# A change to a kernel

A Trainium2 kernel in Tile for eight cores. Each change is traced through the code before it is run; then its result is given, and at the end why.

## The inputs

From the reference program:

~~~python
kernel_name = 'mk_adj_preln_d2_adj_r2_7ee320'
~~~

The reference program's inputs, by name, type and shape, before any split over the cores:

~~~text
x: bfloat16 [8192, 128]
adj: bfloat16 [8192, 8192]
L0_gnn_W: bfloat16 [128, 128]
L0_gnn_b: bfloat16 [128]
L1_gnn_gcn_w: bfloat16 [128, 128]
L1_gnn_gcn_b: bfloat16 [128]
L1_gnn_ln_g: bfloat16 [128]
L1_gnn_ln_b: bfloat16 [128]
L1_gnn_w_in: bfloat16 [128, 512]
L1_gnn_conv_w: bfloat16 [256, 4]
L1_gnn_conv_b: bfloat16 [256]
L1_gnn_w_xp: bfloat16 [256, 40]
L1_gnn_w_dt: bfloat16 [8, 256]
L1_gnn_b_dt: bfloat16 [256]
L1_gnn_A_log: bfloat16 [256, 16]
L1_gnn_D_skip: bfloat16 [256]
L1_gnn_w_out: bfloat16 [256, 128]
~~~

## The kernel

This version passes the check below.

~~~python
from collections import deque
import numpy as np
import concourse.bass as bass
import concourse.tile as tile
from concourse import mybir
from concourse.masks import make_identity
BF = mybir.dt.bfloat16
F32 = mybir.dt.float32
AF = mybir.ActivationFunctionType
ALU = mybir.AluOpType
PSUM = bass.MemoryType.PSUM
def input_shard_spec():
    return {}
def kernel(tc, ins, outs):
    nc = tc.nc
    V, S, G, T = nc.vector, nc.scalar, nc.gpsimd, nc.tensor
    x, adj, out = ins["x"], ins["adj"], outs[0]
    W0, b0 = ins["L0_gnn_W"], ins["L0_gnn_b"]
    gcn_w, gcn_b = ins["L1_gnn_gcn_w"], ins["L1_gnn_gcn_b"]
    ln_g, ln_b = ins["L1_gnn_ln_g"], ins["L1_gnn_ln_b"]
    w_in, conv_w, conv_b = ins["L1_gnn_w_in"], ins["L1_gnn_conv_w"], ins["L1_gnn_conv_b"]
    w_xp, w_dt, b_dt = ins["L1_gnn_w_xp"], ins["L1_gnn_w_dt"], ins["L1_gnn_b_dt"]
    A_log, D_skip, w_out = ins["L1_gnn_A_log"], ins["L1_gnn_D_skip"], ins["L1_gnn_w_out"]
    S.preload_act_table_set("natural_log_exp_and_others")
    pid = nc.sync.partition_id()
    waves = [[0], [1], [2, 3], [4, 5], [6, 7]]
    pairs = [[0, 1], [2, 3], [4, 5], [6, 7]]
    NW = len(waves)
    wof = {b: (w, j) for w, bl in enumerate(waves) for j, b in enumerate(bl)}
    NB = [len(bl) for bl in waves]
    rv = [nc.dram_tensor(f"rv{b}", [4, 16, 8, 128], BF, kind="Internal") for b in range(8)]
    bcr = [nc.dram_tensor(f"bcr{b}", [32, 8, 128], BF, kind="Internal") for b in range(8)]
    oall = [nc.dram_tensor(f"oall{b}", [8, 128, 128], BF, kind="Internal") for b in range(8)]
    mask_c = nc.inline_tensor(np.array([[0.0]] + [[1.0]] * 7, np.float32))
    per = tc.alloc_tile_pool(name="per", bufs=1)
    big = tc.alloc_tile_pool(name="big", bufs=1)
    BB = 64 * 128 * 2
    adjT = [big.tile([128, 64, NB[w] * 128], BF, name=f"adjT{w}", offset=waves[w][0] * BB) for w in range(NW)]
    haloT = per.tile([128, 64, 24], BF, name="haloT")
    h2all = per.tile([128, 8, 1024], BF, name="h2all")
    x1 = per.tile([128, 8, 128], F32, name="x1")
    ident = per.tile([128, 128], BF, name="ident")
    identf = per.tile([128, 128], F32, name="identf")
    yr = [per.tile([128, 2, 128], BF, name=f"yr{b}") for b in range(8)]
    drecv = [y[0:8, :, :].rearrange("p h t -> p (h t)").bitcast(F32) for y in yr]
    epsc = per.tile([128, 2], F32, name="epsc")
    WT = per.tile([128, 128], BF, name="WT")
    gw = per.tile([128, 128], BF, name="gw")
    b0bc = per.tile([128, 128], BF, name="b0bc")
    Wk = per.tile([128, 4, 256], BF, name="Wk")
    wz = per.tile([128, 256], BF, name="wz")
    wbc = per.tile([128, 2, 32], BF, name="wbc")
    wo = per.tile([128, 2, 128], BF, name="wo")
    vec = per.tile([128, 14], F32, name="vec")
    vb = per.tile([128, 9], BF, name="vb")
    Asc = per.tile([128, 4], F32, name="Asc")
    mask = per.tile([128, 1], F32, name="mask")
    selY = per.tile([128, 32], BF, name="selY")
    Cm = per.tile([128, 128], BF, name="Cm")
    J1 = per.tile([128, 128], BF, name="J1")
    dinv_own = per.tile([128, 8], F32, name="dinv_own")
    dinv = per.tile([128, 8, 8], F32, name="dinv")
    rr = per.tile([128, 8], F32, name="rr")
    h3h = per.tile([128, 24], BF, name="h3h")
    W2 = per.tile([128, 2, 256], BF, name="W2")
    mb = per.tile([128, 1], F32, name="mb")
    SO = 7 * BB
    wnat = big.tile([128, 128], BF, name="wnat", offset=SO)
    wxc = big.tile([128, 256], BF, name="wxc", offset=SO + 256)
    cwb = big.tile([128, 1024], BF, name="cwb", offset=SO + 768)
    wxp = big.tile([128, 2, 40], BF, name="wxp", offset=SO + 3072)
    wdt = big.tile([8, 256], BF, name="wdt", offset=SO + 3328)
    wxT = big.tile([8, 2, 128], BF, name="wxT", offset=SO + 3840)
    av = big.tile([128, 4], BF, name="av", offset=SO + 2816)
    ae = big.tile([128, 4], F32, name="ae", offset=SO + 2848)
    gb, gv, bv = vec[:, 0:1], vec[:, 1:2], vec[:, 2:3]
    cb, ncb, zb, nzb, bdt, Dk = vec[:, 3:5], vec[:, 5:7], vec[:, 7:9], vec[:, 9:11], vec[:, 11:13], vb[:, 5:7]
    hp = tc.alloc_tile_pool(name="hp", bufs=1)
    hall = hp.tile([128, 8, 1024], BF, name="hall")
    xo = hp.tile([128, 8, 128], BF, name="xo")
    h0 = hp.tile([128, 8, 128], BF, name="h0")
    shared = [hall[:], h2all[:]] + [y[:] for y in yr]
    shared += [t[:, :, :, :] for t in rv] + [t[:, :, :] for t in bcr] + [t[:, :, :] for t in oall]
    with tc.collective(replica_groups=[list(range(8))], shared_outs=shared, sems=16 + 4 * 8) as cc, tc.manual_schedule():
        sems = list(cc.sems)
        make_identity(nc, ident[:])
        make_identity(nc, identf[:])
        V.memset(epsc[:, 0:1], 1e-5)
        V.memset(epsc[:, 1:2], 1e-9)
        V.memset(J1[:], 1.0 / 128)
        G.tensor_tensor(Cm[:], ident[:], J1[:], op=ALU.subtract)
        idv = ident[:].rearrange("p (g d) -> p g d", g=4)
        G.tensor_add(selY[:], idv[:, 0, :], idv[:, 1, :])
        G.tensor_add(selY[:], selY[:], idv[:, 2, :])
        G.tensor_add(selY[:], selY[:], idv[:, 3, :])
        with tc.tile_pool(name="warm", bufs=1, space=PSUM) as wps:
            wt_ = wps.tile([128, 128], BF, name="wt_")
            for _ in range(40):
                T.transpose(wt_[:], ident[:], ident[:])
        def rstd(dst, src, eps):
            S.activation(dst, src, AF.Ln, bias=epsc[:, 0:1] if eps == 1e-5 else epsc[:, 1:2])
            S.activation(dst, dst, AF.Exp, scale=-0.5)
        lp = tc.alloc_tile_pool(name="ln0", bufs=1)
        xv = x[:, :].rearrange("(b c p) m -> c p b m", c=8, p=128)
        st0 = lp.tile([128, 8, 6], F32, name="st0")
        mv0 = lp.tile([128, 8, 2], F32, name="mv0")
        def layer0_norm(p):
            bs = (2 * p, 2 * p + 1)
            pr = slice(2 * p, 2 * p + 2)
            for b in bs:
                V.bn_stats(out=st0[:, b, :], in_=xo[:, b, :])
            for b in bs:
                V.bn_aggr(out=mv0[:, b, :], in_=st0[:, b, :])
            for b in bs:
                V.tensor_scalar(h0[:, b, :], xo[:, b, :], mv0[:, b, 0:1], 0.0, op0=ALU.subtract, op1=ALU.max)
            S.activation(rr[:, pr], mv0[:, pr, 1], AF.Ln, bias=epsc[:, 0:1])
            S.activation(rr[:, pr], rr[:, pr], AF.Copy, scale=-0.5)
        def send_h0(p):
            sl = slice(p * 256, p * 256 + 256)
            sm_ = sems[0] if p == 0 else sems[12 + p]
            inc = cc.remote_dma_broadcast_einops(hall[:, :, sl], h0[:, 2 * p:2 * p + 2, :].rearrange("p b f -> p (b f)"),
                                                 remote_sem=sm_, repeat="R p c -> S p R c")
            cc.wait_inc(sm_, inc, acquire=[hall[:, :, sl]])
        Av = A_log[:, :].rearrange("(h s p) (g i) -> s h g p i", h=2, s=8, g=4)
        small = deque([
            (wnat[:], W0[:, :]),
            (cwb[:], conv_w[:, :].rearrange("c k -> (c k)").unsqueeze(0).to_broadcast([128, 1024])),
            (wxc[:], w_in[:, 0:256]),
            (wxp[:], w_xp[:, :].rearrange("(h p) c -> p h c", h=2)),
            (wdt[:], w_dt[:, :]),
            (vb[:, 2:3], ln_b[:].unsqueeze(1)),
            (wz[:], w_in[:, 256:512]),
            (vb[:, 3:5], conv_b[:].rearrange("(h p) -> p h", h=2)),
            (vb[:, 0:1], gcn_b[:].unsqueeze(1)),
            (vb[:, 1:2], ln_g[:].unsqueeze(1)),
            (vb[:, 7:9], b_dt[:].rearrange("(h p) -> p h", h=2)),
        ] + [(av[g * 32 + h * 16:g * 32 + h * 16 + 16, :], Av[bass.ds(pid, 1), h, g, :, :].rearrange("s p i -> (s p) i"))
             for g in range(4) for h in range(2)] + [
            (mask[:], mask_c[bass.ds(pid, 1), :].to_broadcast([128, 1])),
            (b0bc[:], b0[:].unsqueeze(0).to_broadcast([128, 128])),
            (gw[:], gcn_w[:, :]),
            (vb[:, 5:7], D_skip[:].rearrange("(h p) -> p h", h=2)),
            (wo[:], w_out[:, :].rearrange("(h p) c -> p h c", h=2)),
        ])
        def load_small():
            if small:
                o, i = small.popleft()
                nc.sync.dma_start(out=o, in_=i)
        def setup_t(ps):
            T.transpose(ps[:, 0:64].bitcast(BF), wnat[:], ident[:])
            for h in range(2):
                T.transpose(ps[0:8, 64 + h * 64:128 + h * 64].bitcast(BF), wxp[:, h, 0:8], ident[:])
            V.tensor_copy(WT[:], ps[:, 0:64].bitcast(BF))
            V.tensor_copy(wxT[:].rearrange("p h c -> p (h c)"), ps[0:8, 64:192].bitcast(BF))
        def setup_wk(k):
            cwv = cwb[:].rearrange("p (c k) -> p k c", k=4)
            G.tensor_tensor(Wk[:, k, :], wxc[:], cwv[:, k, :], op=ALU.mult)
        def setup_wbc():
            for h in range(2):
                for w in range(2):
                    G.tensor_copy(wbc[:, h, :].rearrange("p (g w i) -> p w g i", g=4, w=2)[:, w, :, :],
                                  wxp[:, h, 8 + 16 * w:24 + 16 * w].rearrange("p (g i) -> p g i", g=4))
        def setup_w2(ps):
            for h in range(2):
                T.matmul(ps[:, h * 256:h * 256 + 256], lhsT=wxT[:, h, :], rhs=wdt[:], start=True, stop=True)
            V.tensor_copy(W2[:].rearrange("p h c -> p (h c)"), ps[:])
        def setup_vec():
            V.tensor_copy(vec[:, 0:3], vb[:, 0:3])
            V.tensor_copy(bdt, vb[:, 7:9])
            S.activation(ae[:], av[:], AF.Exp)
            V.tensor_scalar(Asc[:], ae[:], -1.0, 0.0, op0=ALU.mult, op1=ALU.add)
            V.tensor_scalar(mb[:], mask[:], -1.0, bv, op0=ALU.add, op1=ALU.mult)
        def setup_bias(ps):
            lb = vb[:, 2:3]
            for h in range(2):
                for tap in range(4):
                    T.matmul(ps[:, h:h + 1], lhsT=Wk[:, tap, h * 128:(h + 1) * 128], rhs=lb, start=(tap == 0), stop=(tap == 3))
            for h in range(2):
                T.matmul(ps[:, 2 + h:3 + h], lhsT=wz[:, h * 128:(h + 1) * 128], rhs=lb, start=True, stop=True)
            V.tensor_tensor(cb, ps[:, 0:2], vb[:, 3:5], op=ALU.add)
            V.tensor_copy(zb, ps[:, 2:4])
            V.tensor_scalar(ncb, cb, -1.0, 0.0, op0=ALU.mult, op1=ALU.add)
            V.tensor_scalar(nzb, zb, -1.0, 0.0, op0=ALU.mult, op1=ALU.add)
        adv = adj[:, :].rearrange("(b c p) m -> c b p m", c=8, p=128)
        adh = adj[:, :].rearrange("(a q) m -> a q m", q=128)
        acc0 = tc.alloc_tile_pool(name="acc0", bufs=1, space=PSUM)
        a0A = acc0.tile([128, 4, 128], F32, name="a0A")
        a0B = acc0.tile([128, 2, 128], F32, name="a0B")
        a0C = acc0.tile([128, 2, 128], F32, name="a0C")
        a0 = [a0A[:, 0:2, :], a0A[:, 2:4, :], a0B[:], a0C[:]]
        npool = tc.alloc_tile_pool(name="nat", bufs=5)
        sm = tc.alloc_tile_pool(name="sm", bufs=2)
        tps = tc.alloc_tile_pool(name="tp", bufs=2, space=PSUM)
        dps = tc.alloc_tile_pool(name="dps", bufs=1, space=PSUM)
        def hblk(c, b):
            return hall[:, c, b * 128:(b + 1) * 128]
        def arhs(q, b):
            w, j = wof[b]
            return adjT[w][:, q, j * 128:(j + 1) * 128]
        started = set()
        def mm0(s, p):
            bank = (0, 0, 0, 0, 1, 1, 2, 2)[p]
            first = bank not in started
            started.add(bank)
            for c in range(8):
                T.matmul(a0[p // 2][:, p % 2, :], lhsT=hblk(c, s), rhs=arhs(s * 8 + c, p), start=first and c == 0,
                         stop=(s == 7 and c == 7), skip_group_check=True)
        pend = deque()
        def drain(n):
            while pend and n > 0:
                mm0(*pend.popleft())
                n -= 1
        dsums = {}
        def load(b, kc):
            nt = npool.tile([128, 2048], BF, name="nt")
            cs = slice(kc * 2048, kc * 2048 + 2048)
            nc.sync.dma_start(out=nt[:], in_=adv[bass.ds(pid, 1), b, :, cs].rearrange("a p m -> (a p) m"))
            return nt
        hnat = big.tile([24, 8192], BF, name="hnat", offset=6 * BB)
        def load_halo():
            nc.sync.dma_start(out=hnat[0:3, :], in_=adh[bass.ds((pid + 63) % 64, 1), 125:128, :].rearrange("a p m -> (a p) m"))
            nc.sync.dma_start(out=hnat[3:24, :], in_=adh[bass.ds(pid + 7, 7, step=8), 125:128, :])
        jkA = h2all[:, 0:2, :].rearrange("p c f -> p (c f)")
        jkD = h2all[:, 2:4, :].rearrange("p c f -> p (c f)")
        def degree(b, kc, nt):
            if kc == 0:
                dsums[b] = sm.tile([128, 5], F32, name="dp")
            dp = dsums[b]
            if kc == 3:
                V.tensor_scalar(jkD[:, 0:1280], nt[:, 0:1280], 1.0, 0.0, op0=ALU.mult, op1=ALU.add, accum_out=dp[:, 3:4])
                S.activation(jkA[:, 0:768], nt[:, 1280:2048], AF.Copy, accum_out=dp[:, 4:5])
            elif kc < 2:
                G.tensor_tensor(h2all[:, 4 + kc, :], nt[:, 0:1024], nt[:, 1024:2048], op=ALU.add)
            else:
                S.activation(jkA, nt[:], AF.Copy, accum_out=dp[:, kc:kc + 1])
            if kc in (1, 2):
                S.activation(jkA[:, 0:1024], h2all[:, 3 + kc, :], AF.Copy, accum_out=dp[:, kc - 1:kc])
        pts = {}
        def transp(b, kc, nt):
            pt = tps.tile([128, 16, 128], BF, name="pt")
            pts[b, kc] = pt
            rows = 128 if b < 8 else 24
            for c in range(16):
                o = c * 128 + (kc * 2048 if b == 8 else 0)
                T.transpose(pt[:, c, 0:rows], nt[0:rows, o:o + 128], ident[0:rows, 0:rows])
        def evac(b, kc):
            pt = pts.pop((b, kc))
            qs = slice(kc * 16, kc * 16 + 16)
            if b < 8:
                w, j = wof[b]
                V.tensor_copy(adjT[w][:, qs, j * 128:(j + 1) * 128], pt[:])
            else:
                V.tensor_copy(haloT[:, qs, :], pt[:, :, 0:24])
        def sum_d(b):
            dsum = sm.tile([128, 1], F32, name="dsum")
            V.tensor_reduce(out=dsum[:], in_=dsums[b][:], op=ALU.add, axis=mybir.AxisListType.X)
            S.activation(dsum[:], dsum[:], AF.Ln, bias=epsc[:, 1:2])
            rss[b] = sm.tile([128, 1], F32, name="rs")
            S.activation(rss[b][:], dsum[:], AF.Exp, scale=-0.5, bias=rr[:, b:b + 1])
            S.activation(dinv_own[:, b:b + 1], dsum[:], AF.Exp, scale=-0.5)
        rss = {}
        drt = {}
        def send_pe(b):
            drt[b] = dps.tile([128, 512], F32, name="dr")
            T.matmul(drt[b][0:1, 0:128], lhsT=rss[b][:], rhs=identf[:], start=True, stop=True)
        def send_d(b):
            dsend = sm.tile([1, 128], F32, name="dsend")
            V.tensor_copy(dsend[:], drt.pop(b)[0:1, 0:128])
            inc = cc.remote_dma_broadcast_einops(drecv[b], dsend[:], remote_sem=sems[1 + b],
                                                 repeat="R p c -> S (R p) c")
            cc.wait_inc(sems[1 + b], inc, acquire=[drecv[b]])
        def recv_pe(b):
            drt[b] = dps.tile([128, 512], F32, name="dr")
            T.transpose(drt[b][:, 128:136], drecv[b], identf[0:8, 0:8])
        def recv_d(b):
            V.tensor_copy(dinv[:, b, :], drt.pop(b)[:, 128:136])
            if b == 7:
                for c in range(8):
                    V.tensor_scalar(hblk(c, b), hblk(c, b), dinv[:, b, c:c + 1], 0.0, op0=ALU.mult, op1=ALU.add)
            else:
                hb = hall[:, :, b * 128:(b + 1) * 128]
                G.tensor_tensor(hb, hb, dinv[:, b, :].unsqueeze(2).to_broadcast([128, 8, 128]), op=ALU.mult)
        known, loaded = [], []
        def know(b):
            known.append(b)
            for p in loaded:
                pend.append((b, p))
        def have(b):
            loaded.append(b)
            for k in known:
                pend.append((k, b))
        nts = {}
        order = [(b, kc) for b in range(8) for kc in range(4)]
        nload = 0
        def load_upto(n):
            nonlocal nload
            while nload < min(n, 32):
                nts[order[nload]] = load(*order[nload])
                nload += 1
        load_upto(2)
        nc.sync.dma_start(out=xo[:], in_=xv[bass.ds(pid, 1)].rearrange("c p b m -> (c p) b m"))
        load_upto(5)
        for t, (b, kc) in enumerate(order):
            load_upto(t + 1)
            nt = nts.pop((b, kc))
            degree(b, kc, nt)
            transp(b, kc, nt)
            drain(1 + (t % 2))
            if kc == 1 and b > 0:
                send_pe(b - 1)
            if kc == 0 and b > 1:
                recv_pe(b - 2)
            evac(b, kc)
            if t < 4:
                layer0_norm(t)
            if t == 0:
                send_h0(0)
            if kc == 0 and b > 0:
                sum_d(b - 1)
            if kc == 1 and b > 0:
                send_d(b - 1)
            if kc == 0 and b > 1:
                recv_d(b - 2)
            if kc == 3:
                have(b)
            if kc == 2 and b > 1:
                know(b - 2)
            if t in (6, 13, 20):
                send_h0({6: 1, 13: 2, 20: 3}[t])
            load_upto(t + 6)
            if t >= 4:
                load_small()
            if t in (10, 12, 14):
                load_small()
            if t == 7:
                load_halo()
            if t in (14, 16, 18, 20):
                transp(8, t // 2 - 7, hnat)
                evac(8, t // 2 - 7)
            if t == 11:
                setup_t(dps.tile([128, 512], F32, name="dr"))
            if t in (11, 13, 15, 17):
                setup_wk((t - 11) // 2)
            if t == 19:
                setup_wbc()
            if t == 15:
                setup_w2(dps.tile([128, 512], F32, name="dr"))
            if t == 22:
                setup_bias(dps.tile([128, 512], F32, name="dr"))
            if t == 23:
                setup_vec()
        while small:
            load_small()
        sum_d(7)
        rest = sorted(pend, key=lambda sp: sp[1])
        pend.clear()
        pend.extend(rest)
        drain(1)
        recv_pe(6)
        recv_d(6)
        drain(2)
        send_pe(7)
        send_d(7)
        know(6)
        rest = sorted(pend, key=lambda sp: sp[1])
        pend.clear()
        pend.extend(rest)
        drain(max(8, len([1 for sp in pend if sp[1] < 6])))
        recv_pe(7)
        recv_d(7)
        st = lp.tile([128, 8, 6], F32, name="st1")
        mv = lp.tile([128, 8, 2], F32, name="mv1")
        h2 = h0
        def epi_copy(p):
            s0 = sm.tile([128, 2, 128], BF, name="s0")
            S.activation(s0[:], a0[p], AF.Copy)
            return s0
        def epi(p, s0):
            bs = (2 * p, 2 * p + 1)
            po = tps.tile([128, 2, 128], F32, name="po", tag="pt")
            for i in range(2):
                T.matmul(po[:, i, :], lhsT=s0[:, i, :], rhs=WT[:], start=True, stop=True)
            tmp = sm.tile([128, 2, 128], F32, name="tmp")
            for i, b in enumerate(bs):
                V.scalar_tensor_tensor(tmp[:, i, :], po[:, i, :], dinv_own[:, b:b + 1], b0bc[:], op0=ALU.mult, op1=ALU.add)
            for i, b in enumerate(bs):
                V.scalar_tensor_tensor(x1[:, b, :], tmp[:, i, :], 0.0, xo[:, b, :], op0=ALU.max, op1=ALU.add)
            for b in bs:
                V.bn_stats(out=st[:, b, :], in_=x1[:, b, :])
            for b in bs:
                V.bn_aggr(out=mv[:, b, :], in_=st[:, b, :])
            pr = slice(2 * p, 2 * p + 2)
            rstd(mv[:, pr, 1], mv[:, pr, 1], 1e-5)
            for b in bs:
                V.tensor_scalar(h2[:, b, :], x1[:, b, :], mv[:, b, 0:1], 0.0, op0=ALU.subtract, op1=ALU.max)
            for b in bs:
                S.activation(h2[:, b, :], h2[:, b, :], AF.Copy, scale=mv[:, b, 1:2])
            sl = slice(p * 256, p * 256 + 256)
            inc = cc.remote_dma_broadcast_einops(h2all[:, :, sl], h2[:, pr, :].rearrange("p b f -> p (b f)"),
                                                 remote_sem=sems[9 + p], repeat="R p c -> S p R c")
            cc.wait_inc(sems[9 + p], inc, acquire=[h2all[:, :, sl]])
        drain(len([1 for sp in pend if sp[1] < 6]))
        for p in range(3):
            mm0(7, 2 * p)
            mm0(7, 2 * p + 1)
            sA = epi_copy(p)
            drain(3)
            epi(p, sA)
        drain(100)
        mm0(7, 6)
        mm0(7, 7)
        epi(3, epi_copy(3))
        for pool in (dps, tps, sm, npool, acc0, lp, hp):
            pool.release()
        fr = tc.alloc_tile_pool(name="fr", bufs=1, reuse_waits="tile")
        keep = tc.alloc_tile_pool(name="keep", bufs=1, reuse_waits="tile")
        sc = tc.alloc_tile_pool(name="sc", bufs=2, reuse_waits="tile")
        ps = tc.alloc_tile_pool(name="ps1", bufs=1, space=PSUM, reuse_waits="tile")
        uD, sz = {}, {}
        def front(w):
            bl, nb_ = waves[w], NB[w]
            n = nb_ * 128
            m = n + 24 if w == 0 else n
            a1 = ps.tile([128, 256], F32, name="a1")
            if w == 0:
                a1h = ps.tile([128, 256], F32, name="a1h", tag="H", bufs=2)
            for q in range(64):
                b, c = q // 8, q % 8
                T.matmul(a1[:, 0:n], lhsT=h2all[:, c, b * 128:(b + 1) * 128], rhs=adjT[w][:, q, :],
                         start=(q == 0), stop=(q == 63))
                if w == 0:
                    T.matmul(a1h[:, 0:24], lhsT=h2all[:, c, b * 128:(b + 1) * 128], rhs=haloT[:, q, :],
                             start=(q == 0), stop=(q == 63))
                if w >= 2 and q % 16 == 15 and q < 63:
                    yield
            yield
            s1 = fr.tile([128, 256], BF, name="s1")
            S.activation(s1[:, 0:n], a1[:, 0:n], AF.Copy)
            if w == 0:
                S.activation(s1[:, n:m], a1h[:, 0:24], AF.Copy)
            hps = ps.tile([128, 256], F32, name="hps", tag="H", bufs=2)
            T.matmul(hps[:, 0:m], lhsT=gw[:], rhs=s1[:, 0:m], start=True, stop=True)
            hr = fr.tile([128, 256], BF, name="hr")
            S.activation(hr[:, 0:m], hps[:, 0:m], AF.Relu, bias=gb)
            cen = ps.tile([128, 256], F32, name="cen", tag="H", bufs=2)
            T.matmul(cen[:, 0:m], lhsT=Cm[:], rhs=hr[:, 0:m], start=True, stop=True)
            sq = fr.tile([128, 256], BF, name="sq")
            S.activation(sq[:, 0:m], cen[:, 0:m], AF.Square)
            var = ps.tile([128, 256], F32, name="var", tag="H", bufs=2)
            T.matmul(var[:, 0:m], lhsT=J1[:], rhs=sq[:, 0:m], start=True, stop=True)
            rs = fr.tile([128, 256], F32, name="rs")
            rstd(rs[:, 0:m], var[:, 0:m], 1e-5)
            yield
            h3 = fr.tile([128, 2, 131], BF, name="h3")
            V.scalar_tensor_tensor(h3[:, 0:nb_, 3:131], cen[:, 0:n].rearrange("p (j t) -> p j t", t=128), gv,
                                   rs[:, 0:n].rearrange("p (j t) -> p j t", t=128), op0=ALU.mult, op1=ALU.mult)
            if w == 0:
                V.scalar_tensor_tensor(h3h[:], cen[:, n:m], gv, rs[:, n:m], op0=ALU.mult, op1=ALU.mult)
                V.tensor_scalar(h3h[:, 0:3], h3h[:, 0:3], mask[:, 0:1], mb[:, 0:1], op0=ALU.mult, op1=ALU.add)
            V.tensor_copy(h3[:, 0:nb_, 0:3], h3h[:, bl[0] * 3:bl[0] * 3 + nb_ * 3].rearrange("p (j r) -> p j r", r=3))
            xc = ps.tile([128, 2, 2, 128], F32, name="xc")
            zp = ps.tile([128, 2, 2, 128], F32, name="zp")
            for h in range(2):
                for j in range(nb_):
                    for tap in range(4):
                        T.matmul(xc[:, h, j, :], lhsT=Wk[:, tap, h * 128:(h + 1) * 128], rhs=h3[:, j, tap:tap + 128],
                                 start=(tap == 0), stop=(tap == 3))
            e1 = fr.tile([128, 2, 2, 128], F32, name="e1")
            e1v = e1[:, :, 0:nb_, :]
            for h in range(2):
                S.activation(e1[:, h, 0:nb_, :], xc[:, h, 0:nb_, :], AF.Exp, scale=-1.0, bias=ncb[:, h:h + 1])
            S.activation(e1v, e1v, AF.Ln, bias=1.0)
            S.activation(e1v, e1v, AF.Exp, scale=-1.0)
            for h in range(2):
                T.matmul(zp[:, h, 0:nb_, :], lhsT=wz[:, h * 128:(h + 1) * 128], rhs=h3[:, 0:nb_, 3:131], start=True, stop=True)
            yield
            u = fr.tile([128, 2, 2, 128], BF, name="u")
            for h in range(2):
                V.scalar_tensor_tensor(u[:, h, 0:nb_, :], xc[:, h, 0:nb_, :], cb[:, h:h + 1], e1[:, h, 0:nb_, :],
                                       op0=ALU.add, op1=ALU.mult)
            dtp = ps.tile([128, 2, 256], F32, name="dtp", tag="D")
            for j in range(2):
                for h in range(2):
                    T.matmul(dtp[:, j, 0:n], lhsT=W2[:, h, j * 128:(j + 1) * 128], rhs=u[:, h, 0:nb_, :], start=(h == 0), stop=(h == 1))
            dbc = ps.tile([32, 256], F32, name="dbc", tag="H", bufs=2)
            for h in range(2):
                T.matmul(dbc[:, 0:n], lhsT=wbc[:, h, :], rhs=u[:, h, 0:nb_, :], start=(h == 0), stop=(h == 1))
            ab = fr.tile([128, 2, 256], F32, name="ab")
            rl = fr.tile([128, 2, 256], F32, name="rl", tag="e1")
            for h in range(2):
                S.activation(ab[:, h, 0:n], dtp[:, h, 0:n], AF.Abs, bias=bdt[:, h:h + 1])
            S.activation(ab[:, :, 0:n], ab[:, :, 0:n], AF.Exp, scale=-1.0)
            S.activation(ab[:, :, 0:n], ab[:, :, 0:n], AF.Ln, bias=1.0)
            bcs = fr.tile([32, 2, 128], BF, name="bcs")
            S.activation(bcs[:, 0:nb_, :], dbc[:, 0:n].rearrange("p (j t) -> p j t", t=128), AF.Copy)
            for j, b in enumerate(bl):
                sm_ = sems[17 + 4 * b]
                inc = cc.remote_dma_broadcast_einops(bcr[b][:, :, :], bcs[:, j, :], remote_sem=sm_, repeat="R p t -> S p R t")
                cc.wait_inc(sm_, inc, acquire=[bcr[b][:, :, :]])
            yield
            for h in range(2):
                V.tensor_scalar(rl[:, h, 0:n], dtp[:, h, 0:n], bdt[:, h:h + 1], 0.0, op0=ALU.add, op1=ALU.max)
            dtw = fr.tile([128, 4, 2, 128], BF, name="dtw")
            V.tensor_tensor(dtw[:, 0:2, 0:nb_, :], ab[:, :, 0:n].rearrange("p h (j t) -> p h j t", t=128),
                            rl[:, :, 0:n].rearrange("p h (j t) -> p h j t", t=128), op=ALU.add)
            V.tensor_tensor(dtw[:, 2:4, 0:nb_, :], dtw[:, 0:2, 0:nb_, :], u[:, :, 0:nb_, :], op=ALU.mult)
            for j, b in enumerate(bl):
                sm_ = sems[16 + 4 * b]
                inc = cc.remote_dma_broadcast_einops(rv[b][:, :, :, :], dtw[:, :, j, :], remote_sem=sm_,
                                                     rearrange="R (S p) q t -> S q p R t", sizes=dict(p=16))
                cc.wait_inc(sm_, inc, acquire=[rv[b][:, :, :, :]])
            e2 = fr.tile([128, 2, 2, 128], F32, name="e2", tag="e1")
            e2v = e2[:, :, 0:nb_, :]
            for h in range(2):
                S.activation(e2[:, h, 0:nb_, :], zp[:, h, 0:nb_, :], AF.Exp, scale=-1.0, bias=nzb[:, h:h + 1])
            S.activation(e2v, e2v, AF.Ln, bias=1.0)
            S.activation(e2v, e2v, AF.Exp, scale=-1.0)
            yield
            uD[w] = keep.tile([128, 2, nb_, 128], BF, name=f"uD{w}")
            sz[w] = keep.tile([128, 2, nb_, 128], BF, name=f"sz{w}")
            for h in range(2):
                V.scalar_tensor_tensor(sz[w][:, h, :, :], zp[:, h, 0:nb_, :], zb[:, h:h + 1], e2[:, h, 0:nb_, :],
                                       op0=ALU.add, op1=ALU.mult)
            for h in range(2):
                G.tensor_tensor(uD[w][:, h, :, :], u[:, h, 0:nb_, :], Dk[:, h:h + 1].unsqueeze(2).to_broadcast([128, nb_, 128]), op=ALU.mult)
            yield
        hst, blk, ats, hcs, bbs, yps, ysbs, ops, obs = {}, {}, {}, {}, {}, {}, {}, {}, {}
        def scan_load(b):
            rvv = rv[b][:, :, :, :].rearrange("(x h) p r t -> (h p) x (r t)", x=2)
            bcv = bcr[b][:, :, :].rearrange("(g w i) r t -> g w i (r t)", w=2, g=4)
            dwt = sc.tile([128, 2, 1024], BF, name="dwt")
            BC = big.tile([128, 2, 4, 1024], BF, name=f"BC{b}", offset=(b % 2) * 2 * BB)
            for g in range(4):
                nc.sync.dma_start(out=dwt[g * 32:g * 32 + 32, :, :], in_=rvv)
            for wq in range(2):
                for g in range(4):
                    nc.sync.dma_start(out=BC[g * 32:g * 32 + 32, wq, :, :],
                                      in_=bcv[g, wq].unsqueeze(0).to_broadcast([32, 4, 1024]))
            blk[b] = (dwt, BC)
        def step_exp(n):
            b, i = n // 4, n % 4
            ats[n] = big.tile([128, 1024], F32, name=f"a{n}", offset=BB + (n % 3) * 4096)
            S.activation(ats[n][:], blk[b][0][:, 0, :], AF.Exp, scale=Asc[:, i:i + 1])
        def on_pool(n):
            return n % 2 == 1 and n >= 4
        def step_bb(n):
            b, i = n // 4, n % 4
            if on_pool(n):
                bbs[n] = big.tile([128, 1024], BF, name=f"bb{n}", offset=BB + 12288 + (n // 2 % 2) * 2048)
            else:
                bbs[n] = sc.tile([128, 1024], BF, name="bb", bufs=1)
            (G if on_pool(n) else V).tensor_tensor(bbs[n][:], blk[b][0][:, 1, :], blk[b][1][:, 0, i, :], op=ALU.mult)
        def step_scan(n):
            b, i = n // 4, n % 4
            if b % 2 == 0:
                h_ = sc.tile([128, 1024], BF, name=f"h{i}", bufs=1)
            else:
                h_ = big.tile([128, 1024], BF, name=f"hb{n}", offset=3 * BB + i * 2048)
            init = 0.0 if b == 0 else hst[n - 4][:, 1023:1024]
            V.tensor_tensor_scan(h_[:], ats[n][:], bbs[n][:], init, op0=ALU.mult, op1=ALU.add)
            hst[n] = h_
        def step_hc(n):
            b, i = n // 4, n % 4
            hcs[n] = sc.tile([128, 1024], BF, name="hc", bufs=3)
            G.tensor_tensor(hcs[n][:], hst[n][:], blk[b][1][:, 1, i, :], op=ALU.mult)
        def step_y(n):
            b, i = n // 4, n % 4
            if i == 0:
                yps[b] = ps.tile([32, 2, 512], F32, name="yp")
            for q in range(2):
                T.matmul(yps[b][:, q, :], lhsT=selY[:], rhs=hcs[n][:, q * 512:(q + 1) * 512], start=(i == 0), stop=(i == 3))
        def y_out(b):
            ysb = big.tile([32, 8, 128], BF, name=f"ysb{b}", offset=3 * BB + 8192 + (b % 2) * 2048)
            S.activation(ysb[:].rearrange("p r t -> p (r t)"), yps[b][:].rearrange("p q t -> p (q t)"), AF.Copy)
            sm_ = sems[18 + 4 * b]
            inc = cc.remote_dma_broadcast_einops(yr[b][:], ysb[:], remote_sem=sm_,
                                                 rearrange="R (h p) S t -> S (R p) h t", sizes=dict(h=2))
            cc.wait_inc(sm_, inc, acquire=[yr[b][:]])
        def tail_a(b):
            w, j = wof[b]
            gt = fr.tile([128, 2, 128], BF, name="gt")
            V.tensor_tensor(gt[:], yr[b][:], uD[w][:, :, j, :], op=ALU.add)
            V.tensor_tensor(gt[:], gt[:], sz[w][:, :, j, :], op=ALU.mult)
            ops[b] = ps.tile([128, 128], F32, name="op", tag="H", bufs=2)
            for h in range(2):
                T.matmul(ops[b][:], lhsT=gt[:, h, :], rhs=wo[:, h, :], start=(h == 0), stop=(h == 1))
        def tail_b(b):
            ob = fr.tile([128, 128], BF, name="ob")
            V.tensor_tensor(ob[:], ops[b][:], x1[:, b, :], op=ALU.add)
            sm_ = sems[19 + 4 * b]
            inc = cc.remote_dma_broadcast_einops(oall[b][:, :, :], ob[:], remote_sem=sm_, repeat="R p f -> S R p f")
            cc.wait_inc(sm_, inc, acquire=[oall[b][:, :, :]])
        def store(b):
            nc.sync.dma_start(out=out[b * 1024:(b + 1) * 1024, :].rearrange("(p r) f -> p (r f)", p=128),
                              in_=oall[b][:, :, :].rearrange("r p c -> (r p c)").rearrange("(q z) -> q z", q=128))
        fronts = [front(w) for w in range(NW)]
        def stages(*ws):
            for w in ws:
                next(fronts[w], None)
        stages(0, 0, 0, 0)
        stages(1)
        stages(0)
        scan_load(0)
        stages(0)
        stages(1)
        stages(2, 2)
        step_exp(0)
        step_exp(1)
        stages(1)
        todo = deque([(1, 2), (1, 2), (1, 2), (2,), (2,), (2,), (2, 3)] + [(3,)] * 7 + [(3, 4)] + [(4,)] * 8)
        for n in range(36):
            b, i = n // 4, n % 4
            if n < 32:
                if n >= 2:
                    step_y(n - 2)
                if i == 0 and b >= 2:
                    tail_a(b - 2)
                if i == 1 and b >= 2:
                    tail_b(b - 2)
                if n + 2 < 32:
                    step_exp(n + 2)
                if n >= 1:
                    step_hc(n - 1)
                if n + 2 < 32 and on_pool(n + 2):
                    step_bb(n + 2)
                if not on_pool(n):
                    step_bb(n)
                step_scan(n)
                if todo:
                    stages(*todo.popleft())
                if i == 1 and b >= 1:
                    y_out(b - 1)
                if i == 1 and b < 7:
                    scan_load(b + 1)
                if i == 3 and b >= 2:
                    store(b - 2)
        step_hc(31)
        step_y(30)
        step_y(31)
        y_out(7)
        tail_a(6)
        tail_b(6)
        tail_a(7)
        tail_b(7)
        store(6)
        store(7)
        for pool in (ps, sc, keep, fr):
            pool.release()
    big.release()
    per.release()
~~~

## The check

Each version is built for the chip and then run in the instruction-level simulator with its race detector on. The run must end, and the outputs must be finite and agree with the reference within bounds. A version can fail by a data race, a semaphore race, a deadlock, NaN or inf, wrong values, a read of memory that it has not written, or a refusal by the build. The simulator fills memory that was never written with NaN and refuses most reads of bytes that still belong to an earlier tile. Tile gives a tile its slot at its first write; tiles of one tag take their slots in the order in which the code first writes them, while other ready work may be reordered; a deadlock over slots is found when the kernel is built.

## Change 1, to the kernel above

~~~diff
--- before.py
+++ after.py
@@ -254,11 +254,21 @@
         def sum_d(b):
             dsum = sm.tile([128, 1], F32, name="dsum")
             V.tensor_reduce(out=dsum[:], in_=dsums[b][:], op=ALU.add, axis=mybir.AxisListType.X)
+            V.tensor_scalar(epd[:, b:b + 1], dsum[:], 1e-9, 1e-5, op0=ALU.add, op1=ALU.mult)
             S.activation(dsum[:], dsum[:], AF.Ln, bias=epsc[:, 1:2])
             rss[b] = sm.tile([128, 1], F32, name="rs")
             S.activation(rss[b][:], dsum[:], AF.Exp, scale=-0.5, bias=rr[:, b:b + 1])
             S.activation(dinv_own[:, b:b + 1], dsum[:], AF.Exp, scale=-0.5)
+            S.activation(sqd[:, b:b + 1], dsum[:], AF.Exp, scale=0.5)
+            if b < 7:
+                prescale(b)
+        def prescale(b):
+            S.activation(x1[:, b, :], xo[:, b, :], AF.Copy, scale=sqd[:, b:b + 1])
+            S.activation(Bb[:, b, :], b0bc[:], AF.Copy, scale=sqd[:, b:b + 1])
         rss = {}
+        sqd = lp.tile([128, 8], F32, name="sqd")
+        epd = lp.tile([128, 8], F32, name="epd")
+        Bb = lp.tile([128, 8, 128], BF, name="Bb")
         drt = {}
         def send_pe(b):
             drt[b] = dps.tile([128, 512], F32, name="dr")
@@ -305,8 +315,17 @@
             nt = nts.pop((b, kc))
             degree(b, kc, nt)
             transp(b, kc, nt)
+            if t == 31:
+                sum_d(7)
             drain(1 + (t % 2))
-            if kc == 1 and b > 0:
+            if t == 28:
+                sum_d(6)
+                send_pe(6)
+                send_d(6)
+            if t == 31:
+                send_pe(7)
+                send_d(7)
+            if kc == 1 and 0 < b < 7:
                 send_pe(b - 1)
             if kc == 0 and b > 1:
                 recv_pe(b - 2)
@@ -315,9 +334,9 @@
                 layer0_norm(t)
             if t == 0:
                 send_h0(0)
-            if kc == 0 and b > 0:
+            if kc == 0 and 0 < b < 7:
                 sum_d(b - 1)
-            if kc == 1 and b > 0:
+            if kc == 1 and 0 < b < 7:
                 send_d(b - 1)
             if kc == 0 and b > 1:
                 recv_d(b - 2)
@@ -325,6 +344,9 @@
                 have(b)
             if kc == 2 and b > 1:
                 know(b - 2)
+            if t == 31:
+                recv_pe(6)
+                recv_d(6)
             if t in (6, 13, 20):
                 send_h0({6: 1, 13: 2, 20: 3}[t])
             load_upto(t + 6)
@@ -351,65 +373,55 @@
                 setup_vec()
         while small:
             load_small()
-        sum_d(7)
+        prescale(7)
         rest = sorted(pend, key=lambda sp: sp[1])
         pend.clear()
         pend.extend(rest)
-        drain(1)
-        recv_pe(6)
-        recv_d(6)
-        drain(2)
-        send_pe(7)
-        send_d(7)
+        drain(100)
         know(6)
-        rest = sorted(pend, key=lambda sp: sp[1])
-        pend.clear()
-        pend.extend(rest)
-        drain(max(8, len([1 for sp in pend if sp[1] < 6])))
+        drain(100)
         recv_pe(7)
         recv_d(7)
         st = lp.tile([128, 8, 6], F32, name="st1")
         mv = lp.tile([128, 8, 2], F32, name="mv1")
         h2 = h0
         def epi_copy(p):
-            s0 = sm.tile([128, 2, 128], BF, name="s0")
+            s0 = lp.tile([128, 2, 128], BF, name=f"s0{p}")
             S.activation(s0[:], a0[p], AF.Copy)
             return s0
         def epi(p, s0):
             bs = (2 * p, 2 * p + 1)
             po = tps.tile([128, 2, 128], F32, name="po", tag="pt")
-            for i in range(2):
-                T.matmul(po[:, i, :], lhsT=s0[:, i, :], rhs=WT[:], start=True, stop=True)
-            tmp = sm.tile([128, 2, 128], F32, name="tmp")
             for i, b in enumerate(bs):
-                V.scalar_tensor_tensor(tmp[:, i, :], po[:, i, :], dinv_own[:, b:b + 1], b0bc[:], op0=ALU.mult, op1=ALU.add)
+                T.matmul(po[:, i, :], lhsT=ident[:], rhs=Bb[:, b, :], start=True, stop=False, skip_group_check=True)
+                T.matmul(po[:, i, :], lhsT=s0[:, i, :], rhs=WT[:], start=False, stop=True, skip_group_check=True)
+            pr = slice(2 * p, 2 * p + 2)
             for i, b in enumerate(bs):
-                V.scalar_tensor_tensor(x1[:, b, :], tmp[:, i, :], 0.0, xo[:, b, :], op0=ALU.max, op1=ALU.add)
+                V.scalar_tensor_tensor(x1[:, b, :], po[:, i, :], 0.0, x1[:, b, :], op0=ALU.max, op1=ALU.add)
             for b in bs:
                 V.bn_stats(out=st[:, b, :], in_=x1[:, b, :])
             for b in bs:
                 V.bn_aggr(out=mv[:, b, :], in_=st[:, b, :])
-            pr = slice(2 * p, 2 * p + 2)
-            rstd(mv[:, pr, 1], mv[:, pr, 1], 1e-5)
+            V.tensor_tensor(mv[:, pr, 1], mv[:, pr, 1], epd[:, pr], op=ALU.add)
             for b in bs:
                 V.tensor_scalar(h2[:, b, :], x1[:, b, :], mv[:, b, 0:1], 0.0, op0=ALU.subtract, op1=ALU.max)
+            S.activation(mv[:, pr, 1], mv[:, pr, 1], AF.Ln)
+            S.activation(mv[:, pr, 1], mv[:, pr, 1], AF.Exp, scale=-0.5)
             for b in bs:
                 S.activation(h2[:, b, :], h2[:, b, :], AF.Copy, scale=mv[:, b, 1:2])
             sl = slice(p * 256, p * 256 + 256)
             inc = cc.remote_dma_broadcast_einops(h2all[:, :, sl], h2[:, pr, :].rearrange("p b f -> p (b f)"),
                                                  remote_sem=sems[9 + p], repeat="R p c -> S p R c")
             cc.wait_inc(sems[9 + p], inc, acquire=[h2all[:, :, sl]])
-        drain(len([1 for sp in pend if sp[1] < 6]))
-        for p in range(3):
+        sA = []
+        for p in range(4):
             mm0(7, 2 * p)
             mm0(7, 2 * p + 1)
-            sA = epi_copy(p)
-            drain(3)
-            epi(p, sA)
-        drain(100)
-        mm0(7, 6)
-        mm0(7, 7)
-        epi(3, epi_copy(3))
+            sA.append(epi_copy(p))
+            if p > 0:
+                epi(p - 1, sA[p - 1])
+        epi(3, sA[3])
+        G.tensor_tensor(x1[:], x1[:], dinv_own[:].unsqueeze(2).to_broadcast([128, 8, 128]), op=ALU.mult)
         for pool in (dps, tps, sm, npool, acc0, lp, hp):
             pool.release()
         fr = tc.alloc_tile_pool(name="fr", bufs=1, reuse_waits="tile")
~~~

### Trace

1. The hunks in order.
   - `sum_d` gains a write of `epd`, a write of `sqd`, and `prescale(b)` for `b < 7`.
   - `prescale` writes `x1[:, b, :]` from `xo`, and `Bb[:, b, :]` from `b0bc`.
   - `sqd`, `epd` and `Bb` are new tiles in `lp`.
   - In the load loop, block 6's send moves to t=28 and its sum, already in that trip, moves up within it; block 7's sum and send move to t=31, and `recv_pe(6)`/`recv_d(6)` to t=31. The old places are limited to `0 < b < 7`.
   - After the loop come `prescale(7)`, `drain(100)`, `know(6)`, `drain(100)`.
   - `epi_copy` takes four separate `lp` tiles. `epi` adds a bias matmul with `ident` and `Bb`, reads the prescaled `x1`, and adds `epd` to the variance.
   - The final loop is shifted by one, and a GpSimd multiply by `dinv_own` rescales `x1`.

2. New arithmetic in `sum_d`. `dsum` is the row degree d. `epd` is (d+1e-9)·1e-5, on VectorE, before `dsum` is overwritten by its log. `sqd` is Exp(0.5·Ln d), the root of the degree. `epd` reads raw `dsum` and the Ln comes after it in program order, so Tile orders that write after the read. All operands are [128,1] fp32 in SBUF, legal for their engines.

3. Algebra. The old value was `x1 = max(dinv*po + b0, 0) + xo`. The new one is `max(po + b0*sqrt(d), 0) + xo*sqrt(d)`, which is sqrt(d) times the old value. Its variance is d times the old, and `epd` is d times 1e-5, so the normalised `h2` is the same. The last GpSimd multiply by `dinv_own` restores `x1` for `tail_b`. If every input has been written, the values agree apart from the bf16 rounding of `Bb`.

4. Who writes the sources of `prescale`? For `xo`, the load is issued before the loop, between `load_upto(2)` and `load_upto(5)`, so it precedes t=4. For `sqd`, the Exp is on the line above. For `b0bc`, the only writer is the entry `(b0bc[:], b0[:].unsqueeze(0).to_broadcast([128, 128]))` in `small`, issued by `load_small`. When does that entry leave the deque?

5. The deque by hand. First come 11 entries: wnat, cwb, wxc, wxp, wdt, vb[2:3], wz, vb[3:5], vb[0:1], vb[1:2], vb[7:9]. Then 8 `av` entries make 19. `mask` is number 20 and `b0bc` number 21. `if t >= 4: load_small()` pops one a trip, and `if t in (10, 12, 14)` pops one more.
   - After t=4: 1 popped, which is wnat.
   - After t=10: 7+1 = 8.
   - After t=14: 11+3 = 14.
   - After t=20: 17+3 = 20, `mask` the last.
   - At t=21: number 21, `b0bc`.

   The diff does not touch the deque or these calls.

6. `prescale` by hand. `sum_d(b - 1)` runs at kc=0 with 0<b<7, that is t=4, 8, 12, 16, 20, 24 for blocks 0 to 5. It stands before the `load_small` of its trip. Block 6 comes at t=28, block 7 after the loop. So `S.activation(Bb[:, b, :], b0bc[:], AF.Copy, scale=sqd[:, b:b + 1])` is issued at t=4, 8, 12, 16 and 20 with no earlier write of `b0bc`. Blocks 0 to 4 read it unwritten; blocks 5, 6 and 7 read it written.

7. Can an order rescue those reads? A later write cannot become the source of an earlier read. Tracking by access history makes the t=21 DMA wait for the reads, a write after read. The block is also under `tc.manual_schedule()`. `per` tiles have their own space and nothing else in the kernel writes `b0bc`. In the old code its first reader was `epi`, after the loop, so the late load was harmless. The read at t=4 therefore meets bytes never written, on every schedule; its NaN fill would go through `Bb` into `po`.

8. The single `dr` buffer. At t=28, `send_pe(6)` takes it and `send_d(6)` reads and pops it; then `recv_pe(5)`, `recv_d(5)`. At t=31, send 7 completes its pop, then receive 6 takes the next. No tile is held over another's first write, so no cycle is seen. Semaphores `sems[1+b]` are still used once each.

9. Block order for layer 0. `know(5)` happens at t=30, and `have(7)` at t=31 is followed by `recv_d(6)`. `know(6)` then queues eight pairs, `drain(100)` runs them all, and `recv_d(7)` scales hall block 7 before `mm0(7, ...)`. `start` is set on the first matmul of each bank only, as before.

10. `po` in PSUM. For i=0 a start matmul, then an accumulating one; for i=1 the same in other columns of that bank. The Trainium skill's PSUM page says a `first_mm` clears written-bits of the whole bank, not data. Group 0 is finished by then, so its sum stays.

11. Space in bytes per partition, rounded to 32. `big` is 131072; `per` adds to 34592; `hp` 16384+2048+2048 = 20480; `npool` 5×4096 = 20480. `lp` was 512 and gains 32+32+2048+4×512 = 4160, giving 4672. `sm` was 4288 and loses `s0` 1024 and `tmp` 2048, leaving 1216. The sum is 212512. The SBUF page of the Trainium skill gives about 208 KiB usable, about 212,800, so it fits by about 300 bytes.

12. Weighing. The tight space sum fits, and the sends, PSUM groups and algebra hold. The fault met first, and certain, is the t=4 read of `b0bc`, whose only write is issued at t=21. The forecast is a refused read of unwritten memory; NaN downstream would be the same fault seen later.

Verdict before the run: it reads memory that it has not written, or goes out of bounds (chance of passing: 3 in 100).

### Result

The version read memory that it had not written, or went out of bounds.

~~~text
concourse.bass_interp.WorkerFailure: Worker process crashed during simulation: 1 (exit code 1), 2 (exit code 1), 3 (exit code 1), 5 (exit code 1), 6 (exit code 1), 7 (exit code 1), 8 (exit code 1)
Worker 1 raised RuntimeError: Attempt to read data for sbuf tensor b0bc_125 (id: 27) accessed memory that's uninitialized
(The other workers' errors are in this exception's `raised`, and on stderr.)
~~~

## Trying a fix

Steps 5 and 6 found this fault: worker 1's `b0bc_125` is the `b0bc` that `prescale` reads at t=4, before its t=21 load. The repair must issue that load before the loop; moving it to the deque's front is insufficient, since t=4 pops after `sum_d(0)`.

~~~diff
--- before.py
+++ after.py
@@ -138,5 +138,4 @@
              for g in range(4) for h in range(2)] + [
             (mask[:], mask_c[bass.ds(pid, 1), :].to_broadcast([128, 1])),
-            (b0bc[:], b0[:].unsqueeze(0).to_broadcast([128, 128])),
             (gw[:], gcn_w[:, :]),
             (vb[:, 5:7], D_skip[:].rearrange("(h p) -> p h", h=2)),
@@ -310,4 +309,5 @@
         load_upto(2)
         nc.sync.dma_start(out=xo[:], in_=xv[bass.ds(pid, 1)].rearrange("c p b m -> (c p) b m"))
+        nc.sync.dma_start(out=b0bc[:], in_=b0[:].unsqueeze(0).to_broadcast([128, 128]))
         load_upto(5)
         for t, (b, kc) in enumerate(order):
~~~

The load of `b0bc` now precedes every `prescale`, so Tile makes each read wait for it. Entries 1 to 20 keep their trips; `gw`, the `D_skip` columns and `wo` come one pop earlier, `gw` and `wo` into tiles of their own, `D_skip` into columns of `vb` of its own. No space is added. The degree exchange, the PSUM groups and the rescaled `x1` show no second fault on recount. What remains is a fault after t=4 that the early stop hid, such as a remote race or rounding out of bounds. Chance of passing: 85 in 100.

The patched version passed the check.

The passing run confirms that issuing the `b0bc` load before the loop is enough, and that no second fault stood behind it for this checker; the patched version was not run on a chip. The message named no instruction, so "reads at t=4" is likely, not shown. The patch cures the fault and keeps all of change 1. It moves the `b0bc` DMA from t=21 to a place ahead of the last three `nt` loads issued before the loop, and of every `nt` load issued in the loop. The try's "must issue that load before the loop" is too strict: a load issued in the loop ahead of `sum_d(0)` at t=4 would do, and so would calling `prescale` only after the load at t=21.

## Why change 1 failed

The deciding rule is the stated check: a version can fail by a read of memory that it has not written, as this one did, and a DMA issued later cannot supply an earlier read. Before the change the late load was safe, because `epi`, after the loop, was the first reader. By the code, the values on a chip would be wrong too: the bias blocks of five row blocks in `Bb` would be built from whatever bytes SBUF held, and would enter `po` (not run).

The trace in hindsight. Right cause. Steps 5 and 6 decided it, and both hold on a recount, as does step 11's total.

The result confirms the named tensor. It does not show which of the five reads tripped. The patched version settles for the checker what steps 3, 8, 9, 10 and 11 closed, since it keeps those lines; no second fault showed.

To carry over. When a change moves the first read of a constant ahead of the place where its load was known to be done, find where that load is issued and compare it with the earliest read. Where the loads leave a queue in a loop, count the trip at which this one leaves, and its place within the trip.
